# A change to a kernel

A Trainium2 kernel in raw Bass. Each change is traced through the code before it is run; then its result is given, and at the end why.

## The inputs

From the reference program:

~~~python
kernel_name = 'mk_cond_seq_d4_seqx_r4_2cd273'
~~~

The reference program's inputs, by name, type and shape:

~~~text
x: float32 [4, 512, 256]
cond_256: float32 [4, 64]
L0_cond_weight: float32 [256]
L0_cond_bias: float32 [256]
L0_cond_lin_w: float32 [256, 64]
L0_cond_lin_b: float32 [256]
L1_cond_Wd: float32 [128, 256]
L1_cond_bd: float32 [128]
L1_cond_Wu: float32 [256, 128]
L1_cond_bu: float32 [256]
L1_cond_Wdd: float32 [32768, 64]
L1_cond_bdd: float32 [32768]
L1_cond_Wdu: float32 [32768, 64]
L1_cond_bdu: float32 [32768]
L2_cond_norm_w: float32 [256, 64]
L2_cond_up_w: float32 [2048, 256]
L2_cond_down_w: float32 [256, 1024]
L3_cond_attn_gamma_w: float32 [256, 64]
L3_cond_attn_beta_w: float32 [256, 64]
L3_cond_W_q: float32 [256, 256]
L3_cond_W_k: float32 [256, 256]
L3_cond_W_v: float32 [256, 256]
L3_cond_W_o: float32 [256, 256]
L3_cond_attn_alpha_w: float32 [256, 64]
L3_cond_ffn_gamma_w: float32 [256, 64]
L3_cond_ffn_beta_w: float32 [256, 64]
L3_cond_gate_w: float32 [1024, 256]
L3_cond_hidden_w: float32 [1024, 256]
L3_cond_out_w: float32 [256, 1024]
L3_cond_out_b: float32 [256]
L3_cond_ffn_alpha_w: float32 [256, 64]
~~~

## The kernel

This version passes the check below. Parts that the changes do not touch are left out, as marked.

~~~python
from contextlib import ExitStack
import concourse.bass as bass
from concourse import mybir
F32 = mybir.dt.float32
F32R = mybir.dt.float32r
BF16 = mybir.dt.bfloat16
ACT = mybir.ActivationFunctionType
ALU = mybir.AluOpType
AX = mybir.AxisListType
B, L, D = 4, 512, 256
P = 128
C = D // P
T = L // P
CND = 64
BN = 128
FF = 1024
FT = FF // P
HID = 1024
HT = HID // P
NH, DH = 16, 16
G = 4
# ... lines 22 to 26 left out
KROWS = 3 * 32
# ... lines 28 to 31 left out
HP = 8
HALF_PIECE = 256
PIECES = 3
STAGES = 4
SLOT = 2
HALF = L // 2
# ... lines 38 to 42 left out
def build(nc, x, cond_t, cond_blk, vec_w, alpha_w, vecs, out_b, hyp_base, hyp_bias, hyp_w,
          up_w, down_w, qk_w, vo_w, gh_w, out_w, out):
    ctx = ExitStack()
    with ctx:
        def sb(name, shape, dt=F32):
            return ctx.enter_context(nc.sbuf_tensor(name, shape, dt))
        def sem(name):
            return ctx.enter_context(nc.semaphore(name))
        upw = [sb(f"upw_{p}", [P, C, 2 * FF], F32R) for p in ("hi", "lo")]
        qkw = [sb(f"qkw_{p}", [P, C, 2 * D], F32R) for p in ("hi", "lo")]
        vow = sb("vow", [P, C, 2 * D])
        ghw = [sb(f"ghw_{p}", [P, C, 2 * HID], F32R) for p in ("hi", "lo")]
        outw = [sb(f"outw_{p}", [P, HT, D], F32R) for p in ("hi", "lo")]
# ... lines 56 to 61 stand in the diff
        w_sq = sb("w_sq", [P, C])
        prm_all = sb("prm_all", [P, B, NQ])
        prm = sb("prm", [P, NQ])
        condT = sb("condT", [CND, B])
        cond_bc = sb("cond_bc", [CND, P])
        hblk = sb("hblk", [P, 32])
        alpha = sb("alpha", [P, 2 * D])
        alpha_ob = sb("alpha_ob", [P, D])
        outb = sb("outb", [P, D])
        consts = sb("consts", [P, 4])
        eps5, eps6, magic = consts[:, 0:1], consts[:, 1:2], consts[:, 2:3]
        bn = sb("bn", [P, T, 6])
        mv = sb("mv", [P, T, 2])
        stat = sb("stat", [P, 12, T])
        SD0, RS0, SS2, SD2, RS2, AM, AMC, SQ, DQ, SS, SDN, RSN = range(12)
        wstat = sb("wstat", [P, 4])
        mx = sb("mx", [P, 2, G * T])
        warm = sb("warm", [P, 1])
        rden = sb("rden", [P, T, G])
        mrow = [sb(f"mrow_{p}", [G * T, P], F32R) for p in ("hi", "lo")]
        act_both = sb("act", [P, 2 * C, L], F32R)
        act = [act_both[:, p * C:(p + 1) * C, :] for p in range(2)]
        split = sb("split", [P, 8, L], F32R)
        kst = [sb(f"kst{i}", [P, G // 2, L], F32R) for i in range(3)]
        qst = [sb(f"qst{i}", [P, G, L], F32R) for i in range(2)] + [act_both]
        inp = kst[0:2]
        vals = sb("vals", [P, T, NH, VW])
        arena = sb("arena", [P, 9216])
        dn_s = [split[:, 4 + p, :] for p in range(2)]
        hyp_s = [split[:, 6 + p, :] for p in range(2)]
        qk_s = [[split[:, 4 * p + n, :] for n in range(4)] for p in range(2)]
        hh_s = [[split[:, 2 * p + n, :] for n in range(2)] for p in range(2)]
        def keys_of(g):
            return kst[(g + 2) % 3]
        def cut(first_col, columns, **dims):
            v = arena[:, first_col:first_col + columns]
            if not dims:
                return v
            names = " ".join(dims)
            first = list(dims)[:-1]
            return v.rearrange(f"p ({names}) -> p {names}", **{k: dims[k] for k in first})
        probs = cut(0, 4096, r=2, i=G, n=L)
        hbuf = cut(0, 2048, r=2, f=FF)
        q16 = cut(5120, 1024).bitcast(BF16).rearrange("p (r f) -> p r f", r=2)
        fT = cut(2048, 1024, c=C, n=L)
        gl = cut(3072, 1024, r=2, n=512)
        dn_f = cut(3072, 512)
        squares = {"L2": cut(2048, 1024, t=T, d=D), "attention": cut(3072, 1024, t=T, d=D),
                   "SwiGLU": cut(5120, 1024, t=T, d=D)}
        sg = cut(0, 1024, r=2, n=L)
        hh = cut(1024, 1024, r=2, n=L)
        x_tok = cut(4096, 1024, t=T, d=D)
        x2T = cut(5120, 1024, c=C, n=L)
        otok = cut(5120, 1024, t=T, d=D)
        x2_tok = x_tok
        x4_tok = cut(6144, 1024, t=T, d=D)
        x3_tok = cut(7168, 1024, t=T, d=D)
        xn3 = cut(0, 1024, t=T, d=D)
        xn4 = cut(8192, 1024, t=T, d=D)
        oS = cut(8192, 1024, r=2, n=L)
        qT8 = cut(8192, 1024).bitcast(BF16).rearrange("p (r f n) -> p r f n", r=2, f=FT)
        oT = cut(6144, 1024, c=C, n=L)
        tmpz = cut(0, 1024, t=T, d=D)
        piece = cut(0, 3072, r=PIECES, g=4, n=HALF_PIECE)
        vecw_in = [x2T[0:CND, 0, :], x2T[0:CND, 1, :], vow[0:CND, 1, :]]
        down_in = hypw[:, :, :].rearrange("p b n -> p (b n)")
# ... lines 128 to 133 stand in the diff
        psum = ctx.enter_context(nc.psum_tensor("psum", [P, 8, 512], F32))
        bank = [psum[:, i, :] for i in range(8)]
        first_dn = bank[6]
        small_in, params_in, hblk_in, vow_in, stage_in, down_sem, piece_in, hyp_moved, x_in = (
            [sem("small_in"), sem("params_in"), sem("hblk_in"), sem("vow_in"), [sem(f"stage_in{i}") for i in range(STAGES)], sem("down_in_s"),
             [sem(f"piece_in{i}") for i in range(PIECES)], sem("hyp_moved"), sem("x_in")])
        hyp_stored = [sem("hyp_stored0"), sem("hyp_stored1")]
        keys_free = sem("keys_free")
        queries_in = [sem(f"queries_in{i}") for i in range(3)]
        keys_in = [sem(f"keys_in{i}") for i in range(3)]
        hblk_set = sem("hblk_set")
        act_zero, keys_ones = sem("act_zero"), sem("keys_ones")
# ... lines 146 to 151 stand in the diff
        e_half, e_piece = sem("pe_half"), sem("pe_piece")
        (e_prm, e_wsum, e_alpha, e_l0T, e_down, e_up, e_x2tok, e_vg, e_qT, e_y, e_n1T, e_qk, e_v,
         e_max, e_maxT, e_score, e_pvk, e_oT, e_onT, e_wo, e_n2T, e_gh, e_out) = [
            sem("pe_" + n) for n in ("prm wsum alpha l0T down up x2tok vg qT y n1T qk v max maxT score "
                                     "pvk oT onT wo n2T gh out").split()]
        (a_tanh, a_hyp, a_whi, a_sd0, a_x1, a_dn, a_h2, a_x2tok, a_ss2, a_sd2, a_gelu, a_round, a_qT, a_ss3,
         a_sd3, a_h3, a_qk, a_v, a_mrow, a_p, a_o, a_onT, a_ss4, a_sd4, a_h4, a_silu) = [
            sem("act_" + n) for n in ("tanh hyp whi sd0 x1 dn h2 x2tok ss2 sd2 gelu round qT ss3 sd3 h3 qk v "
# ... lines 160 to 174 stand in the diff
        FIRST_MAX = G * T + LEAD
        def max_tiles(g, k):
# ... lines 177 to 182 stand in the diff
        SMALL = 4
        block = ctx.enter_context(nc.Block())
        @block.sync
        def _(sp):
            def load(p):
                m, s, col = p // (2 * HP), p % (2 * HP) // 2, p % 2 * HALF_PIECE
                if p >= PIECES:
                    sp.wait_ge(e_piece, p - PIECES + 1)
                sp.dma_start(piece[:, p % PIECES, :, :],
                             hyp_w[m].rearrange("p (g s n) -> p g s n", g=4, s=HP)[:, :, s, col:col + HALF_PIECE]
                             ).then_inc(piece_in[p % PIECES], 16)
            def fetch(m):
                for hf in range(2):
                    sp.wait_ge(hyp_stored[hf], 16 * 4 * (m + 1) * HP // SLOT // 2)
                if m == 0:
                    sp.wait_ge(d_downq, 1)
                    for r in range(C):
                        sp.dma_start(hypw[:, :, r * BN:(r + 1) * BN],
                                     hyp_out[0, 4 * r:4 * r + 4, :].rearrange("b (p n) -> p b n", p=P)
                                     ).then_inc(hyp_moved, 16)
                else:
                    for first, last, moved in ((0, 1, hyp_moved), (1, B, hyp_rest)):
                        for r in range(2):
                            sp.dma_start(hypw[CND * r:CND * r + CND, first:last, D:2 * D],
                                         hyp_out[1, 4 * r + first:4 * r + last, :]
                                         .rearrange("b (p n) -> p b n", p=CND)).then_inc(moved, 16)
            sp.dma_start(hblk[:, 0:8], cond_blk).then_inc(hblk_in, 16)
            load(0)
            sp.dma_start(condT[:, :], cond_t).then_inc(params_in, 16)
            sp.dma_start(vec[:, :], vecs).then_inc(params_in, 16)
            for i in range(3):
                sp.dma_start(vecw_in[i], vec_w[:, 512 * i:512 * i + 512]).then_inc(params_in, 16)
            for p in range(1, 2 * NPIECE):
                load(p)
                if p == 2:
                    sp.dma_start(x_tok[:, :, :], x[0:L, :].rearrange("(t p) d -> p t d", p=P)
                                 ).then_inc(x_first, 16)
                if p == 4:
                    sp.dma_start(alpha[:, :], hyp_base).then_inc(small_in, 16)
                    sp.dma_start(bias_in, hyp_bias).then_inc(small_in, 16)
                if p == 6:
                    sp.dma_start(down_in, down_w).then_inc(down_sem, 16)
# ... lines 225 to 237 stand in the diff
                if g == 2:
                    sp.wait_ge(act_zero, b + 1)
                for k, part in enumerate((0, 1, 0)):
                    for e in range(2):
                        src = split[32 * g + DH * e:32 * g + DH * e + DH, 4 * part:4 * part + 2, :]
                        dst = qst[g % 3][32 * k + DH * e:32 * k + DH * e + DH, e::2, :]
                        sp.dma_start(dst.bitcast(F32), src.bitcast(F32)).then_inc(queries_in[g % 3], 16)
            def maxima_rows(b, g):
                for k, ready in enumerate((a_mrow, d_mrow)):
                    sp.wait_ge(ready, b * NG + g + 1)
                    dst = qst[g % 3][KROWS + k:KROWS + k + 1, :, :].rearrange("p i (t n) -> p (i t) n", t=T)
                    sp.dma_start(dst.bitcast(F32), mrow[k][:, :].bitcast(F32)).then_inc(rows_in, 16)
            def batch(b, last):
                if not last:
                    sp.wait_ge(d_x3, b * T + T)
                    sp.dma_start(x_tok[:, :, :], x[bass.ds(b * L + L, L), :].rearrange("(t p) d -> p t d", p=P)
                                 ).then_inc(x_in, 16)
                sp.wait_ge(a_qk, b * 4 + 2)
                sp.wait_ge(d_qk, b * 4 + 2)
                for g in range(3):
                    stack_q(b, g)
                maxima_rows(b, 0)
                maxima_rows(b, 1)
                stack_q(b, 3)
                maxima_rows(b, 2)
                maxima_rows(b, 3)
                sp.wait_ge(d_outs, b * 2 + 2)
                sp.dma_start(out[bass.ds(b * L, L), :].rearrange("(t p) d -> p t d", p=P), x4_tok[:, :, :]
                             ).then_inc(out_done, 16)
            with sp.Fori(0, B - 1) as b:
                batch(b, False)
            batch(B - 1, True)
            sp.wait_ge(out_done, 16 * B + 16)
        POOL_READY = 6
        @block.gpsimd
        def _(pool):
# ... lines 274 to 284 left out
            def stack_k(b, g):
# ... lines 286 to 288 left out
                    pool.sem_inc(keys_free, 1)
                for k, part in enumerate((0, 0, 1)):
                    src = split[32 * g:32 * g + 32, 4 * part + 2:4 * part + 4, :]
                    pool.dma_start(keys_of(g)[32 * k:32 * k + 32, :, :].bitcast(F32), src.bitcast(F32)
                                   ).then_inc(keys_in[g % 3], 16)
            def load_stage(n):
# ... lines 295 to 305 stand in the diff
                pool.wait_ge(e_vg, b * 8 + 1)
                pool.sem_inc(keys_free, 1)
                pool.memset(qst[2][:, :, :].bitcast(F32), 0.0).then_inc(act_zero, 1)
                pool.wait_ge(act_zero, b + 1)
                pool.wait_ge(a_qk, b * 4 + 4)
                pool.wait_ge(d_qk, b * 4 + 4)
# ... lines 312 to 319 left out
        def _(s):
            def tanh():
                s.wait_ge(e_prm, 1)
# ... lines 323 to 325 left out
            def store(h):
                m, k = h * SLOT // HP, h * SLOT % HP
                s.wait_ge(a_hyp, SLOT * (h + 1))
                for g in range(4):
                    col = (g * HP + k) * 512
                    s.dma_start(hyp_out[m, :, col:col + SLOT * 512],
                                hy[32 * g:32 * g + 8, h % 2, :, :].rearrange("p s n -> p (s n)")
                                ).then_inc(hyp_stored[h % 2], 16)
            def hyp(n):
                s.wait_ge(e_piece, 2 * (n + 1))
                h = n // SLOT
                if h >= 2:
                    s.wait_ge(hyp_stored[h % 2], 16 * 4 * (h // 2))
                s.activation(hy[:, h % 2, n % SLOT, :], bank[HYP_BANK[n % 3]], ACT.Copy,
                             scale=HYP_SCALE).then_inc(a_hyp, 1)
                if n % SLOT == SLOT - 1:
# ... lines 342 to 348 stand in the diff
                s.activation(dst, src, ACT.Copy).then_inc(a_whi, 1)
            def affine(b, done, src, cols, col_s, col_b, hi, signal, full=fT):
                for k in range(2):
                    for c in range(C):
                        if k == 0 and done is not None:
                            s.wait_ge(done, b * C + c + 1)
                        scale = w_sq[:, c:c + 1] if col_s is None else prm[:, col_s + c:col_s + c + 1]
                        to = (hi if k == 0 else full)[:, c, cols]
                        s.activation(to, src(c), ACT.Identity, scale=scale,
                                     bias=prm[:, col_b + c:col_b + c + 1]).then_inc(signal, 1)
            def half_affine(b, h, done, bank_no, col_s, col_b, hi, signal):
                s.wait_ge(done, b * 2 + h + 1)
                affine(b, None, lambda c: bank[bank_no][:, HALF * c:HALF * c + HALF],
                       slice(HALF * h, HALF * h + HALF), col_s, col_b, hi, signal)
            def square(tiles, src, spare, ss, signal):
                for t in tiles:
                    s.activation(spare[:, t, :], src[:, t, :], ACT.Square,
# ... lines 366 to 375 left out
            def front_bottleneck(f, full=dn_f):
                s.wait_ge(e_down, f + 1)
                for dst in (dn_s[0], full):
                    s.activation(dst, bank[4], ACT.Relu, bias=vec[:, V_BD:V_BD + 1]).then_inc(a_dn, 1)
# ... lines 380 to 385 left out
                    s.wait_ge(e_x2tok, f * 2 + k + 1)
                    s.activation(x2_tok[:, 2 * k:2 * k + 2, :].rearrange("p t d -> p (t d)"), bank[4 + k],
                                 ACT.Copy).then_inc(a_x2tok, 1)
            def front_rms(f):
                s.wait_ge(a_x2tok, f * 2 + 2)
# ... lines 391 to 397 stand in the diff
                                 bias=magic).then_inc(a_round, 1)
                def qt(t):
                    s.wait_ge(e_qT, b * T + t + 1)
                    if t >= 2:
                        s.wait_ge(e_y, b * T + t - 1)
                    s.activation(qT8[:, t % 2, :, :].rearrange("p f n -> p (f n)"), bank[4].bitcast(BF16),
                                 ACT.Copy).then_inc(a_qT, 1)
                s.wait_ge(d_rs2, b + 1)
                for t in range(T):
                    for j in range(2):
                        n = 2 * t + j
                        s.wait_ge(e_vg, b * 8 + n + 1)
                        if n >= 2:
                            s.wait_ge(d_h, b * 8 + n - 1)
                        s.activation(gl[:, n % 2, :], bank[2 * (n % 2) + 1], ACT.Gelu,
# ... lines 413 to 426 stand in the diff
                s.wait_ge(d_x3, b * T + 4)
                square((3,), x3_tok, squares["attention"], SS, a_ss3)
                s.wait_ge(a_ss3, b * T + 4)
                root(slice(2, 4), SS, SDN, a_sd3)
                half_affine(b, 1, e_n1T, 1, Q_GA, Q_BA, inp[0], a_h3)
# ... lines 432 to 473 left out
                if not last:
                    deviation(b + 1)
                for h in range(2):
                    s.wait_ge(d_x4, b * 2 + h + 1)
                    square((2 * h, 2 * h + 1), x4_tok, squares["SwiGLU"], SS, a_ss4)
# ... lines 479 to 482 left out
                for f in range(HT):
                    s.wait_ge(e_gh, b * HT + f + 1)
                    if f >= 2:
                        s.wait_ge(d_hh, b * (3 * HT) + 3 * (f - 2) + 1)
                    s.activation(sg[:, f % 2, :], bank[2 * (f % 2)], ACT.Silu).then_inc(a_silu, 1)
                    if f == 1 and not last:
                        front_x1(b + 1)
                    if f == 3 and not last:
                        front_bottleneck(b + 1)
                    if f == 6 and not last:
                        front_h2(b + 1)
                    if f == 7 and not last:
                        front_rms(b + 1)
            s.wait_ge(params_in, 16 * 5)
            ns = 0
            for n in range(NPIECE):
                hyp(n)
                if n == AT_PARAMS:
                    tanh()
                if n == AT_STATS:
                    deviation(0)
                if n == AT_TURN:
# ... lines 505 to 516 stand in the diff
        def _(v):
            count = [0]
            def step(ins):
                count[0] += 1
                ins.then_inc(chain, 1)
                v.wait_ge(chain, count[0])
# ... lines 523 to 526 left out
            def target():
                v.wait_ge(small_in, 16 * SMALL)
                v.scalar_tensor_tensor(base[:, :], bias_in, HYP_SCALE, base[:, :], ALU.mult,
                                       ALU.add).then_inc(d_base, 1)
            def absolute_sum():
                v.wait_ge(down_sem, 16)
                v.tensor_reduce(wstat[:, 0:1], down_in, AX.X, ALU.add, apply_absolute_value=True).then_inc(d_wabs, 1)
            def ternary():
                v.wait_ge(e_wsum, 1)
                step(v.tensor_scalar(wstat[:, 1:2], bank[3][:, 0:1], 1.0 / (FF * D), 1e-5, ALU.mult, ALU.max))
                step(v.reciprocal(wstat[:, 2:3], wstat[:, 1:2]))
                step(v.tensor_scalar(down_in, down_in, wstat[:, 2:3], MAGIC, ALU.mult, ALU.add))
# ... lines 539 to 541 left out
            def parameters():
                for c in range(C):
                    w, bias = vec[:, V_W + c:V_W + c + 1], vec[:, V_BIAS + c:V_BIAS + c + 1]
                    b0 = prm_all[:, :, Q_B0 + c]
                    step(v.tensor_scalar(b0, b0, bias, w, ALU.add, ALU.mult))
                    step(v.tensor_scalar(b0, b0, bias, None, ALU.add))
                    step(v.tensor_scalar(prm_all[:, :, Q_S2 + c], bank[0][:, 4 * (C + c):4 * (C + c) + 4], 1.0, None,
                                         ALU.add))
                for k in range(8):
                    v.tensor_copy(prm_all[:, :, Q_GA + k], bank[0][:, 4 * (2 * C + k):4 * (2 * C + k) + 4])
# ... lines 552 to 558 stand in the diff
            def subtract(lo, full, hi, signal):
                v.tensor_tensor(lo, full, hi, ALU.subtract).then_inc(signal, 1)
            def lo_parts(count, ready, hi, lo, signal, cols=slice(0, L), full=fT):
                for c in range(C):
                    v.wait_ge(ready, count * (2 * C) + C + c + 1)
                    subtract(lo[:, c, cols], full[:, c, cols], hi[:, c, cols], signal)
            def front_stats(f, first=None):
                if first is not None:
                    v.wait_ge(first, 16)
                else:
                    v.wait_ge(x_in, f * 16)
                for t in range(T):
                    v.bn_stats(bn[:, t, :], x_tok[:, t, :]).then_inc(d_bn, 1)
                v.wait_ge(d_bn, f * T + T)
# ... lines 573 to 576 left out
            def front_params(f):
# ... lines 578 to 580 left out
                v.reciprocal(stat[:, RS0, :], stat[:, SD0, :]).then_inc(d_rs0, 1)
            def front_norm(f):
                v.wait_ge(d_rs0, f + 1)
                for t in range(T):
                    v.tensor_scalar(x_tok[:, t, :], x_tok[:, t, :], mv[:, t, 0:1], stat[:, RS0, t:t + 1],
                                    ALU.subtract, ALU.mult).then_inc(d_xn, 1)
# ... lines 587 to 591 left out
            def first_weights(m):
                cols = slice(D * m, D * m + D)
                v.wait_ge(hyp_moved, 16 * 2 * (m + 1))
                v.wait_ge(d_base, 1)
                v.tensor_tensor(hypw[:, 0, cols], hypw[:, 0, cols], base[:, cols], ALU.add).then_inc(d_hyps, 1)
                v.wait_ge(d_hyps, m + 1)
# ... lines 598 to 600 left out
            def other_weights():
                v.wait_ge(hyp_rest, 16 * 2)
                for b in range(1, B):
                    v.tensor_tensor(hypw[:, b, :], hypw[:, b, :], base[:, :], ALU.add).then_inc(d_hyps, 1)
                v.wait_ge(d_hyps, B + 1)
# ... lines 606 to 608 left out
            def front_x2(f, c, full=fT):
                v.wait_ge(e_up, f * C + c + 1)
                v.scalar_tensor_tensor(x2T[:, c, :], bank[5 - c], vec[:, V_BU + c:V_BU + c + 1],
                                       full[:, c, :], ALU.add, ALU.add).then_inc(d_x2, 1)
            def front_h2(f):
                for c in range(C):
                    v.wait_ge(a_h2, f * C + c + 1)
                    v.scalar_tensor_tensor(inp[1][:, c, :], x2T[:, c, :], prm[:, Q_S2 + c:Q_S2 + c + 1],
                                           inp[0][:, c, :], ALU.mult, ALU.subtract).then_inc(d_h2, 1)
# ... lines 618 to 624 stand in the diff
                    v.wait_ge(a_round, b * T + t + 1)
                    if t >= 2:
                        v.wait_ge(e_qT, b * T + t - 1)
                    v.tensor_scalar(q16[:, t % 2, :], hbuf[:, t % 2, :], MAGIC, 127.0, ALU.subtract,
                                    ALU.min).then_inc(d_q, 1)
                def down_out(t):
                    v.wait_ge(e_y, b * T + t + 1)
                    v.wait_ge(d_dq, b * T + t + 1)
                    v.scalar_tensor_tensor(x3_tok[:, t, :], bank[5 + t % 2][:, 0:D], stat[:, DQ, t:t + 1],
                                           x2_tok[:, t, :], ALU.mult, ALU.add).then_inc(d_x3, 1)
                def alphas():
                    v.wait_ge(e_alpha, b + 1)
# ... lines 637 to 642 stand in the diff
                        v.wait_ge(a_gelu, b * 8 + n + 1)
                        if t >= 2 and j == 0:
                            v.wait_ge(d_q, b * T + t - 1)
                        v.scalar_tensor_tensor(hbuf[:, t % 2, 512 * j:512 * j + 512], bank[2 * (n % 2)],
                                               stat[:, RS2, t:t + 1], gl[:, n % 2, :], ALU.mult,
                                               ALU.mult).then_inc(d_h, 1)
                        if j == 0 and t >= 1:
# ... lines 650 to 655 stand in the diff
                                    ).then_inc(d_am, 1)
                    v.wait_ge(d_am, b * T + t + 1)
                    v.tensor_scalar(amc, am, 1e-5, 1.0 / 127.0, ALU.max, ALU.mult).then_inc(d_amc, 1)
                    v.wait_ge(d_amc, b * T + t + 1)
                    v.reciprocal(sq, amc).then_inc(d_scale, 1)
                    v.tensor_scalar(dq, amc, wstat[:, 1:2], None, ALU.mult).then_inc(d_dq, 1)
                    if t >= 2:
                        down_out(t - 2)
                def norm(k, h, src, xn, rooted, signal):
                    v.wait_ge(rooted, b * 2 + h + 1)
                    v.reciprocal(stat[:, RSN, 2 * h:2 * h + 2], stat[:, SDN, 2 * h:2 * h + 2]).then_inc(d_rsn, 1)
                    v.wait_ge(d_rsn, b * 4 + 2 * k + h + 1)
                    for t in (2 * h, 2 * h + 1):
                        v.tensor_scalar(xn[:, t, :], src[:, t, :], stat[:, RSN, t:t + 1], None,
                                        ALU.mult).then_inc(signal, 1)
                down_out(T - 2)
                quantised(T - 1)
                norm(0, 0, x3_tok, xn3, a_sd3, d_xn3)
                lo_parts(b * 2, a_h3, inp[0], inp[1], d_h3, slice(0, HALF))
                down_out(T - 1)
                norm(0, 1, x3_tok, xn3, a_sd3, d_xn3)
                lo_parts(b * 2 + 1, a_h3, inp[0], inp[1], d_h3, slice(HALF, L))
                for n in range(4):
                    v.wait_ge(a_qk, b * 4 + n + 1)
                    v.scalar_tensor_tensor(qk_s[1][n], bank[QK_BANK[n]], SCALE if n < 2 else 1.0,
                                           qk_s[0][n], ALU.mult, ALU.subtract).then_inc(d_qk, 1)
# ... lines 682 to 687 left out
                def maxima_lo(g):
                    v.wait_ge(a_mrow, b * NG + g + 1)
                    v.scalar_tensor_tensor(mrow[1][:, :], bank[7][0:G * T, 0:P], -1.0, mrow[0][:, :], ALU.mult,
                                           ALU.subtract).then_inc(d_mrow, 1)
                def heads_out(g):
                    o = bank[7].rearrange("p (t i w) -> p t i w", t=T, i=G)
                    v.wait_ge(e_oT, b * NG + g + 1)
                    v.reciprocal(rden[:, :, :], o[:, :, :, DH]).then_inc(d_rden, 1)
                    v.wait_ge(d_rden, b * NG + g + 1)
                    v.tensor_tensor(otok[:, :, G * DH * g:G * DH * (g + 1)].rearrange("p t (i w) -> p t i w", i=G),
                                    o[:, :, :, 0:DH], rden[:, :, :].unsqueeze(3).to_broadcast([P, T, G, DH]),
                                    ALU.mult).then_inc(d_on, 1)
# ... lines 700 to 704 left out
                for g in range(NG):
                    for k in range(T * G):
                        while u < max_tiles(g, k):
                            maxima(u)
                            u += 1
                        if g + 1 < NG and k == TURN_MAX[g] + 1:
                            maxima_lo(g + 1)
                        if k == TURN_HEADS and g >= 1:
                            heads_out(g - 1)
# ... lines 714 to 727 stand in the diff
                for h in range(2):
                    lo_parts(b * 2 + h, a_h4, act[0], act[1], d_h4, slice(HALF * h, HALF * h + HALF))
                v.wait_ge(d_x4, b * 2 + 2)
                v.tensor_tensor(x3_tok[:, :, :], x4_tok[:, :, :],
                                alpha_ob[:, :].unsqueeze(1).to_broadcast([P, T, D]), ALU.add).then_inc(d_ob, 1)
                for f in range(HT):
                    v.wait_ge(a_silu, b * HT + f + 1)
                    v.tensor_tensor(hh[:, f % 2, :], sg[:, f % 2, :], bank[2 * (f % 2) + 1], ALU.mult
                                    ).then_inc(d_hh, 1)
                    v.wait_ge(d_hh, b * (3 * HT) + 3 * f + 1)
                    if f >= 2:
                        v.wait_ge(e_out, b * HT + f - 1)
                    v.tensor_copy(hh_s[0][f % 2], hh[:, f % 2, :]).then_inc(d_hh, 1)
                    v.wait_ge(d_hh, b * (3 * HT) + 3 * f + 2)
                    subtract(hh_s[1][f % 2], hh[:, f % 2, :], hh_s[0][f % 2], d_hh)
                    if not last:
# ... lines 744 to 758 left out
                both = alpha[:, D:2 * D].unsqueeze(1).to_broadcast([P, 2, D])
                for h in range(2):
                    pair = slice(2 * h, 2 * h + 2)
                    v.tensor_tensor(tmpz[:, pair, :], bank[6 + h].rearrange("p (t d) -> p t d", t=2), both,
                                    ALU.mult).then_inc(d_ff, 1)
                    v.wait_ge(d_ff, b * 2 + h + 1)
                    v.tensor_tensor(x4_tok[:, pair, :], tmpz[:, pair, :], x3_tok[:, pair, :], ALU.add
                                    ).then_inc(d_outs, 1)
                if not last:
                    front_rms(b + 1)
            v.sem_inc(out_done, 16)
            ns = 0
            for n in range(NPIECE):
                if n == AT_PARAMS:
# ... lines 773 to 780 left out
                if n == AT_TURN:
                    lo_parts(0, a_x1, inp[0], inp[1], d_x1, full=x2T)
                    absolute_sum()
                if n == AT_WSUM + 1:
                    ternary()
                if n == AT_DOWN - 1:
# ... lines 787 to 793 stand in the diff
            front_x2(0, 0, x2T)
            front_x2(0, 1, x2T)
# ... lines 796 to 802 stand in the diff
        def _(pe):
            def parameters():
                pe.wait_ge(params_in, 16 * 5)
                for k in range(12):
                    ins = pe.matmul(bank[0][:, 4 * k:4 * k + 4], vecw_in[k // 4][:, P * (k % 4):P * (k % 4) + P], condT[:, :],
                                    start=True, stop=True)
                ins.then_inc(e_prm, 1)
# ... lines 810 to 813 left out
            def hyp(n):
                if n >= 3:
                    pe.wait_ge(a_hyp, n - 2)
                for p in (2 * n, 2 * n + 1):
                    pe.wait_ge(piece_in[p % PIECES], 16 * (p // PIECES + 1))
                    col = p % 2 * HALF_PIECE
                    for g in range(4):
                        ins = pe.matmul(bank[HYP_BANK[n % 3]][32 * g:32 * g + 32, col:col + HALF_PIECE],
                                        hblk[:, :], piece[:, p % PIECES, g, :], start=True, stop=True,
                                        tile_position=(0, 32 * g))
                    ins.then_inc(e_piece, 1)
            def product(dst, lhs, rhs, chunks, start=True, stop=True, skip=False, lo_ready=None):
                terms = [(c, a, 0) for c in chunks for a in (0, 1)] + [(c, 0, 1) for c in chunks]
                for n, (c, a, z) in enumerate(terms):
# ... lines 828 to 830 left out
                    ins = pe.matmul(dst, lhs(a, c), rhs(z, c), start=start and n == 0,
                                    stop=stop and n == len(terms) - 1, skip_group_check=skip)
                return ins
            def turn(b, ready, signal, banks, src):
                for c in range(C):
                    for t in range(T):
                        if c == 0:
                            pe.wait_ge(ready, b * T + t + 1)
                        ins = pe.transpose(banks[c][:, P * t:P * t + P], src[:, t, P * c:P * c + P], ident[:, :])
                    ins.then_inc(signal, 1)
            def turn_half(b, h, ready, signal, dst, src):
                for t in (2 * h, 2 * h + 1):
                    pe.wait_ge(ready, b * T + t + 1)
                    for c in range(C):
                        col = HALF * c + P * (t % 2)
                        ins = pe.transpose(dst[:, col:col + P], src[:, t, P * c:P * c + P], ident[:, :])
# ... lines 847 to 849 left out
            def front_down(f, first=False):
                pe.wait_ge(d_hyp, 1 if first else f + 2)
# ... lines 852 to 859 left out
                            lambda a, c: dn_s[a], range(1)).then_inc(e_up, 1)
            def front_x2tok(f):
                pe.wait_ge(d_x2, f * C + C)
                for k in range(2):
                    for t in (2 * k, 2 * k + 1):
                        for c in range(C):
# ... lines 866 to 872 stand in the diff
                    if t == 0:
                        pe.wait_ge(a_x2tok, b * 2 + 2)
                    else:
                        pe.wait_ge(a_qT, b * T + t)
                    for f in range(FT):
                        ins = pe.transpose(bank[4].bitcast(BF16)[:, P * f:P * f + P],
# ... lines 879 to 888 left out
                for t in range(T):
                    for j in range(2):
# ... lines 891 to 893 left out
                        for k in range(2):
                            col = k * FF + 512 * j
                            ins = product(bank[2 * (n % 2) + k], lambda a, c: inp[a][:, c, P * t:P * t + P],
                                          lambda a, c: upw[a][:, c, col:col + 512], range(C))
# ... lines 898 to 905 left out
                        turn_q(t - 1)
                down(T - 2)
                def project(h, n):
                    cols = slice(HALF * h, HALF * h + HALF)
                    product(bank[QK_BANK[n]][:, cols], lambda a, c: qkw[a][:, c, P * n:P * n + P],
# ... lines 911 to 916 stand in the diff
                            ins = pe.matmul(bank[5 + h][:, D * (t % 2):D * (t % 2) + D],
                                            fT[:, c, P * t:P * t + P], vow[:, c, 0:D],
                                            start=(c == 0), stop=(c == C - 1))
                    ins.then_inc(e_v, 1)
                turn_q(T - 1)
# ... lines 922 to 978 left out
                def turn_out(c):
                    pe.wait_ge(d_on, b * NG + 2 * (c + 1))
                    for t in range(T):
                        ins = pe.transpose(bank[0][:, P * t:P * t + P], otok[:, t, P * c:P * c + P], ident[:, :])
                    ins.then_inc(e_onT, 1)
# ... lines 984 to 991 stand in the diff
                for u in range(FIRST_MAX):
                    max_tile(u)
                    if u == G * T + 1:
                        turn_max(0)
                u = FIRST_MAX
                for g in range(NG):
                    for k in range(T * G):
                        while u < max_tiles(g, k):
# ... lines 1000 to 1023 left out
                pe.wait_ge(a_h4, b * 8 + 2)
                def swiglu_out(f):
                    pe.wait_ge(d_hh, b * (3 * HT) + 3 * f + 3)
                    for t in range(T):
                        ins = product(bank[6 + t // 2][:, (t % 2) * D:(t % 2 + 1) * D],
                                      lambda a, c: hh_s[a][f % 2][:, P * t:P * t + P],
# ... lines 1030 to 1035 stand in the diff
                    for h in range(2) if f == 0 else (None,):
                        if h == 1:
                            pe.wait_ge(a_h4, b * 8 + 6)
                        cols = slice(0, L) if h is None else slice(HALF * h, HALF * h + HALF)
                        for k in range(2):
                            col = k * HID + P * f
                            ins = product(bank[2 * (f % 2) + k][:, cols], lambda a, c: ghw[a][:, c, col:col + P],
# ... lines 1043 to 1047 left out
                    if not last:
# ... lines 1049 to 1059 left out
            for n in range(NPIECE):
                hyp(n)
                if n == AT_PARAMS:
                    parameters()
                    pe.wait_ge(pool_ready, POOL_READY)
                if n == AT_TURN:
                    front_turn(0)
                if n == AT_WSUM:
                    weight_sum()
                if n == AT_DOWN:
# ... lines 1070 to 1078 stand in the diff
    import numpy as np
    import concourse.bacc as bacc
    from concourse.bass_utils import run_bass_kernel_spmd as run
    a = {k: np.asarray(v) for k, v in inputs.items()}
    def chunked(w):
        return w.T.reshape(w.shape[1] // P, P, w.shape[0]).transpose(1, 0, 2)
# ... lines 1085 to 1104 left out
    arrays = {
        "x": a["x"].reshape(B * L, D), "cond_t": cond_t, "cond_blk": cond_blk, "vec_w": vec_w,
# ... lines 1107 to 1110 left out
        "vo_w": np.concatenate([chunked(a["L3_cond_W_" + k]) for k in "vo"], axis=2),
# ... lines 1112 to 1118 left out
    args.append(nc.dram_tensor("out_x", (B * L, D), F32, kind="ExternalOutput").ap())
    build(nc, *args)
    r = run(nc, [arrays], core_ids=[0])
    return r.results[0]["out_x"].reshape(B, L, D)
~~~

## The check

Each version is built for the chip and then run in the instruction-level simulator with its race detector on. The run must end, and the outputs must be finite and agree with the reference within bounds. A version can fail by a data race, a semaphore race, a deadlock, NaN or inf, wrong values, a read of memory that it has not written, or a refusal by the build. The simulator fills memory that was never written with NaN and refuses most reads of bytes that still belong to an earlier tile. The race detector takes semaphore waits and drains, with what follows from them, as order. Queue order serves between TensorE's matmuls and transposes, except in the row-tile case below; on another engine it does not order a compute instruction's write after an earlier compute instruction's read, whatever the distance. It also counts as data races, when nothing orders them, two engines on one PSUM bank and 32-partition quadrant, reads included; two matmuls from different row tiles of one tiling mode into one bank and quadrant; and two Pool instructions in which different Q7 cores both read or both write the same 16 partitions, the cores being counted from each operand's start partition. A wait on an engine's compute instruction covers its earlier compute instructions. Most reads of SBUF or PSUM bytes last written under another tensor's name are refused, padding included.

## Change 1, to the kernel above

~~~diff
--- before.py
+++ after.py
@@ -56,6 +56,7 @@
         downq = sb("downq", [P, FT, D], BF16)
         hypw = sb("hypw", [P, B, 2 * D])
         alphaw = sb("alphaw", [CND, 2 * D])
+        wo_alpha = sb("wo_alpha", [P, C, D])
         ident = sb("ident", [P, P])
         ident16 = sb("ident16", [P, P], BF16)
         vec = sb("vec", [P, 9])
@@ -128,6 +129,7 @@
         bias_in = vow[:, 0, :]
         hy = cut(6144, 2048, h=2, s=2, n=512)
         stage = [cut(col, 512) for col in (3072, 3584, 8192, 8704)]
+        late_stage = [cut(col, 512) for col in (2048, 2560, 6144, 6656)]
         ones = alpha_ob[:, 0:P]
         base = alpha
         hyp_out = nc.dram_tensor("hyp_out", (2, 8, HP * 4 * 512), F32, kind="Internal").ap()
@@ -146,6 +148,7 @@
         rows_in, out_done = sem("rows_in"), sem("out_done")
         pool_ready = sem("pool_ready")
         x_first, hyp_rest = sem("x_first_in"), sem("hyp_rest")
+        d_woalpha = sem("dve_wo_alpha")
         d_held, d_whi = sem("dve_held"), sem("dve_whi")
         chain = sem("dve_chain")
         pchain = sem("pool_chain")
@@ -160,15 +163,16 @@
                                       "mrow p o onT ss4 sd4 h4 silu").split()]
         (d_const, d_wabs, d_downq, d_wlo, d_prm, d_base, d_hyp, d_batch, d_mv, d_xn, d_x1, d_dn, d_x2, d_h2,
          d_rs2, d_h, d_scale, d_q, d_x3, d_xn3, d_h3, d_qk, d_max, d_mrow, d_on, d_onT, d_x4, d_xn4, d_h4,
-         d_hh, d_outs, d_hyps, d_bn, d_rs0, d_alpha, d_am, d_amc, d_dq, d_rsn, d_rden, d_wo, d_ob, d_ff) = [
+         d_hh, d_outs, d_hyps, d_bn, d_rs0, d_alpha, d_am, d_amc, d_dq, d_rsn, d_rden, d_ob, d_ff) = [
             sem("dve_" + n) for n in ("const wabs downq wlo prm base hyp batch mv xn x1 dn x2 h2 rs2 h scale q "
                                       "x3 xn3 h3 qk max mrow on onT x4 xn4 h4 hh outs hyps bn rs0 alpha am amc dq rsn "
-                                      "rden wo ob ff").split()]
+                                      "rden ob ff").split()]
         splits = []
         for src, dst, per in ((up_w, upw, 2 * FF), (qk_w, qkw, 2 * D), (gh_w, ghw, 2 * HID)):
             for c in range(C):
                 for n in range(0, per, 512):
                     splits.append((src[:, c, n:n + 512], dst[0][:, c, n:n + 512], dst[1][:, c, n:n + 512]))
+        LATE = 2 * C * FF // 512 + C
         for f in range(0, HT, 2):
             splits.append(tuple(w[:, f:f + 2, :] for w in (out_w, *outw)))
         NU = NG * G * T
@@ -177,6 +181,8 @@
             n = G * T * g + k + 1
             return min(NU, FIRST_MAX + n + min(n, 10) // 2)
         NSPLIT = len(splits)
+        def staged(n):
+            return (stage if n < LATE else late_stage)[n % STAGES]
         NPIECE = 2 * HP
         HYP_BANK = (1, 2, 7)
         AT_PARAMS, AT_STATS, AT_TURN, AT_WSUM, AT_DOWN = 1, 3, 4, 6, 12
@@ -225,13 +231,12 @@
                 if p == 8:
                     sp.dma_start(alphaw[:, :], alpha_w).then_inc(small_in, 16)
                     sp.dma_start(outb[:, :], out_b.partition_broadcast(P)).then_inc(small_in, 16)
-                if p == 20:
-                    sp.wait_ge(d_base, 1)
-                    sp.wait_ge(e_prm, 1)
-                    sp.dma_start(vow[:, :, :], vo_w).then_inc(vow_in, 16)
                 if p == 2 * (AT_DOWN - 1):
                     fetch(0)
             fetch(1)
+            sp.wait_ge(d_base, 1)
+            sp.wait_ge(e_prm, 1)
+            sp.dma_start(vow[:, :, :], vo_w).then_inc(vow_in, 16)
             def stack_q(b, g):
                 if g >= 3:
                     sp.wait_ge(e_score, b * (NG * T * G) + T * G * (g - 2))
@@ -295,11 +300,16 @@
                 if n >= STAGES:
                     pool.wait_ge(d_wlo, n - STAGES + 1)
                 src = splits[n][0]
-                dst = stage[n % STAGES]
+                dst = staged(n)
                 if len(src.shape) == 3:
                     dst = dst.rearrange("p (a b) -> p a b", b=src.shape[2])
                 pool.dma_start(dst, src).then_inc(stage_in[n % STAGES], 16)
-            for n in range(NSPLIT):
+            for n in range(LATE):
+                load_stage(n)
+            for i in range(2):
+                pool.wait_ge(hyp_stored[i], 16 * 4 * NPIECE // SLOT // 2)
+            pool.wait_ge(e_piece, 2 * NPIECE)
+            for n in range(LATE, NSPLIT):
                 load_stage(n)
             pool.wait_ge(pool_ready, POOL_READY)
             with pool.Fori(0, B) as b:
@@ -342,7 +352,7 @@
                     store(h)
             def weights(n):
                 s.wait_ge(stage_in[n % STAGES], 16 * (n // STAGES + 1))
-                src = stage[n % STAGES]
+                src = staged(n)
                 dst = splits[n][1]
                 if len(dst.shape) == 3:
                     src = src.rearrange("p (a b) -> p a b", b=dst.shape[2])
@@ -391,7 +401,11 @@
                 square(range(T), x2_tok, squares["L2"], SS2, a_ss2)
                 s.wait_ge(a_ss2, f * T + T)
                 root(slice(0, T), SS2, SD2, a_sd2)
-            def batch(b, last):
+            def late_weights(n):
+                for k in (LATE + 2 * n, LATE + 2 * n + 1):
+                    if k < NSPLIT:
+                        weights(k)
+            def batch(b, last, first=False):
                 def rounded(t):
                     s.wait_ge(d_scale, b * T + t + 1)
                     s.activation(hbuf[:, t % 2, :], hbuf[:, t % 2, :], ACT.Identity, scale=stat[:, SQ, t:t + 1],
@@ -413,14 +427,16 @@
                                      scale=stat[:, RS2, t:t + 1]).then_inc(a_gelu, 1)
                         if j == 0 and t >= 1:
                             rounded(t - 1)
+                        if first:
+                            late_weights(n)
                     if t >= 1:
                         qt(t - 1)
                 rounded(T - 1)
                 s.wait_ge(d_x3, b * T + 2)
                 square((0, 1), x3_tok, squares["attention"], SS, a_ss3)
-                qt(T - 1)
                 s.wait_ge(a_ss3, b * T + 2)
                 root(slice(0, 2), SS, SDN, a_sd3)
+                qt(T - 1)
                 s.wait_ge(d_x3, b * T + 3)
                 square((2,), x3_tok, squares["attention"], SS, a_ss3)
                 half_affine(b, 0, e_n1T, 0, Q_GA, Q_BA, inp[0], a_h3)
@@ -505,12 +521,13 @@
                     front_x1(0, x2T)
                 if n == AT_DOWN:
                     front_bottleneck(0, first_dn)
-                while ns < min(NSPLIT, (n + 1) * NSPLIT // (NPIECE - 1)) and n >= AT_PARAMS:
+                while ns < min(LATE, n * LATE // (NPIECE - 4)):
                     weights(ns)
                     ns += 1
             front_h2(0)
             front_rms(0)
-            with s.Fori(0, B - 1) as b:
+            batch(0, False, first=True)
+            with s.Fori(1, B - 1) as b:
                 batch(b, False)
             batch(B - 1, True)
         @block.vector
@@ -552,7 +569,7 @@
                 step(v.tensor_tensor(w_sq[:, :], vec[:, V_W:V_W + C], vec[:, V_W:V_W + C], ALU.mult))
             def weights(n):
                 v.wait_ge(a_whi, n + 1)
-                src, (_, hi, lo) = stage[n % STAGES], splits[n]
+                src, (_, hi, lo) = staged(n), splits[n]
                 if len(hi.shape) == 3:
                     src = src.rearrange("p (a b) -> p a b", b=hi.shape[2])
                 v.tensor_tensor(lo, src, hi, ALU.subtract).then_inc(d_wlo, 1)
@@ -618,7 +635,11 @@
             def front_rms(f):
                 v.wait_ge(a_sd2, f + 1)
                 v.reciprocal(stat[:, RS2, :], stat[:, SD2, :]).then_inc(d_rs2, 1)
-            def batch(b, last):
+            def late_weights(n):
+                for k in (LATE + 2 * n, LATE + 2 * n + 1):
+                    if k < NSPLIT:
+                        weights(k)
+            def batch(b, last, first=False):
                 v.tensor_copy(cond_bc[:, :], condT[:, bass.ds(b, 1)].to_broadcast([CND, P])).then_inc(d_prm, 1)
                 v.wait_ge(d_rs2, b + 1)
                 def quantised(t):
@@ -637,6 +658,11 @@
                     v.tensor_copy(alpha[:, :], bank[7]).then_inc(d_alpha, 1)
                     v.wait_ge(d_alpha, b + 1)
                     v.tensor_tensor(alpha_ob[:, :], alpha[:, D:2 * D], outb[:, :], ALU.mult)
+                    if first:
+                        v.wait_ge(vow_in, 16)
+                    v.tensor_tensor(wo_alpha[:, :, :], vow[:, :, D:2 * D],
+                                    alpha[:, 0:D].unsqueeze(1).to_broadcast([P, C, D]), ALU.mult
+                                    ).then_inc(d_woalpha, 1)
                 for t in range(T):
                     for j in range(2):
                         n = 2 * t + j
@@ -650,6 +676,8 @@
                             quantised(t - 1)
                         if n == 3:
                             alphas()
+                        if first:
+                            late_weights(n)
                     v.wait_ge(d_h, b * 8 + 2 * t + 2)
                     am, amc, sq, dq = [stat[:, k, t:t + 1] for k in (AM, AMC, SQ, DQ)]
                     v.tensor_reduce(am, hbuf[:, t % 2, :], AX.X, ALU.max, apply_absolute_value=True
@@ -714,14 +742,10 @@
                         if k == 4 and g == NG - 1 and not last:
                             front_stats(b + 1)
                 heads_out(NG - 1)
-                both = alpha[:, 0:D].unsqueeze(1).to_broadcast([P, 2, D])
                 for h in range(2):
                     pair = slice(2 * h, 2 * h + 2)
                     v.wait_ge(e_wo, b * 2 + h + 1)
-                    v.tensor_tensor(tmpz[:, pair, :], bank[1 + h].rearrange("p (t d) -> p t d", t=2), both,
-                                    ALU.mult).then_inc(d_wo, 1)
-                    v.wait_ge(d_wo, b * 2 + h + 1)
-                    v.tensor_tensor(x4_tok[:, pair, :], tmpz[:, pair, :], x3_tok[:, pair, :], ALU.add
+                    v.tensor_tensor(x4_tok[:, pair, :], bank[1 + h].rearrange("p (t d) -> p t d", t=2), x3_tok[:, pair, :], ALU.add
                                     ).then_inc(d_x4, 1)
                 for h in range(2):
                     norm(1, h, x4_tok, xn4, a_sd4, d_xn4)
@@ -787,7 +811,7 @@
                     first_weights(0)
                 if n == AT_DOWN:
                     front_bottleneck(0, first_dn)
-                while ns < min(NSPLIT, (n + 1) * NSPLIT // (NPIECE - 1)) and n >= AT_PARAMS:
+                while ns < min(LATE, n * LATE // (NPIECE - 4)):
                     weights(ns)
                     ns += 1
             first_weights(1)
@@ -796,7 +820,8 @@
             front_h2(0)
             front_rms(0)
             other_weights()
-            with v.Fori(0, B - 1) as b:
+            batch(0, False, first=True)
+            with v.Fori(1, B - 1) as b:
                 batch(b, False)
             batch(B - 1, True)
         @block.tensor
@@ -866,7 +891,7 @@
                             ins = pe.transpose(bank[4 + k][:, (t % 2) * D + P * c:(t % 2) * D + P * c + P],
                                                x2T[:, c, P * t:P * t + P], ident[:, :])
                     ins.then_inc(e_x2tok, 1)
-            def batch(b, last):
+            def batch(b, last, first=False):
                 pe.wait_ge(d_h2, b * C + C)
                 def turn_q(t):
                     pe.wait_ge(d_q, b * T + t + 1)
@@ -911,6 +936,8 @@
                             lambda a, c: inp[a][:, c, cols], range(C),
                             lo_ready=(d_h3, b * 4 + 2 * h + 2) if n == 0 else None
                             ).then_inc(e_half if h == 0 else e_qk, 1)
+                if first:
+                    pe.wait_ge(vow_in, 16)
                 def values(h):
                     for t in (2 * h, 2 * h + 1):
                         for c in range(C):
@@ -984,8 +1011,9 @@
                 def attention_out(t, c):
                     if t == 0 and c == 0:
                         pe.wait_ge(a_onT, b * C + 1)
+                        pe.wait_ge(d_woalpha, b + 1)
                     ins = pe.matmul(bank[1 + t // 2][:, D * (t % 2):D * (t % 2) + D], oT[:, c, P * t:P * t + P],
-                                    vow[:, c, D:2 * D], start=(c == 0 and t % 2 == 0), stop=(c == C - 1),
+                                    wo_alpha[:, c, :], start=(c == 0 and t % 2 == 0), stop=(c == C - 1),
                                     skip_group_check=True)
                     if c == C - 1 and t % 2 == 1:
                         ins.then_inc(e_wo, 1)
@@ -1030,6 +1058,8 @@
                                       lambda a, c: outw[a][:, f, :], range(1),
                                       start=(f == 0 and t % 2 == 0), stop=(f == HT - 1), skip=True)
                     ins.then_inc(e_out, 1)
+                if first:
+                    pe.wait_ge(d_wlo, NSPLIT)
                 for f in range(HT):
                     if f >= 2:
                         pe.wait_ge(d_hh, b * (3 * HT) + 3 * (f - 2) + 1)
@@ -1070,9 +1100,9 @@
                     front_down(0, first=True)
             front_up(0)
             front_x2tok(0)
-            pe.wait_ge(vow_in, 16)
-            pe.wait_ge(d_wlo, NSPLIT)
-            with pe.Fori(0, B - 1) as b:
+            pe.wait_ge(d_wlo, LATE)
+            batch(0, False, first=True)
+            with pe.Fori(1, B - 1) as b:
                 batch(b, False)
             batch(B - 1, True)
 def kernel(**inputs):
~~~

### Trace

1. Hunks in order.
- New SBUF tensor `wo_alpha` [128, 2, 256] F32, 2 KiB per partition.
- `late_stage`: four 512-column cuts of `arena` at 2048, 2560, 6144 and 6656.
- Semaphore `d_woalpha` is added and `d_wo` removed.
- `LATE` and `staged(n)` split the weight staging into early and late parts.
- SP: the `vow` load moves from p == 20 to after `fetch(1)`.
- Pool: loads 0..LATE-1, then waits on `hyp_stored` and `e_piece`, then the remaining loads.
- ACT, DVE: `weights` uses `staged`; `late_weights` runs inside a peeled batch 0; prologue pacing changes; ACT's `qt(T - 1)` moves after a `root`.
- DVE: `alphas` writes `wo_alpha`; the attention output loses its multiply through `tmpz`.
- PE: waits on `vow_in` and `d_wlo` move and a wait on `d_woalpha` is added; `wo_alpha` becomes the moving operand of `attention_out`.

2. Counts. `up_w` gives C * 2048/512 = 8 entries, `qk_w` gives 2, `gh_w` gives 8, `out_w` gives 4, so NSPLIT = 22. LATE = 2*2*1024//512 + 2 = 10. The name `LATE` is set after the first three groups and before `out_w` is appended, but it is a formula, so entries 10..21 are `gh_w` and `out_w`. Late entry 10 takes index 10 % 4 = 2 (column 6144), 11 takes 3 (6656), 12 takes 0 (2048), 13 takes 1 (2560). Entry 14 returns to 6144.

3. Prologue pacing: `while ns < min(LATE, n * LATE // (NPIECE - 4))` with NPIECE = 16 is n*10//12. At n = 1 it is 0, at n = 6 it is 5, at n = 12 it is 10. All ten early entries are therefore split by n = 12 on ACT and DVE alike, and `d_wlo` reaches 10 before the loop ends. PE's `pe.wait_ge(d_wlo, LATE)` before batch 0 is met.

4. Pool's gate. `hyp_stored[i]` is awaited at 16*4*16//2//2 = 256. There are 8 stores, four per half, each of 4 DMAs worth 16: 256 exactly. `e_piece` is awaited at 32, and `hyp(n)` on PE gives two per n for 16 trips: 32. So `hy` (6144..8191) has been read out in full by the stores and `piece` (0..3071) has been read in full by the matmuls. Entries 10 and 11 into 6144..7167 are ordered after `hy`; entries 12 and 13 into 2048..3071 are ordered after `piece`.

5. Is anything else using 2048..3071 in the window when entries 12 and 13 arrive? The tensors on that range are `fT = cut(2048, 1024, ...)` and `squares["L2"] = cut(2048, 1024, t=T, d=D)`. For batch 0 the front half passes `x2T` as `full`: `front_x1(0, x2T)`, `front_x2(0, 0, x2T)`, so `fT` is avoided there. But `front_rms(0)` on ACT contains `square(range(T), x2_tok, squares["L2"], SS2, a_ss2)`, and `square` does `s.activation(spare[:, t, :], src[:, t, :], ACT.Square, ...`. With t = 0..3 it writes arena columns 2048..2303, 2304..2559, 2560..2815 and 2816..3071.

6. Order of those writes against the DMAs. Entry 12 is issued after `pool.wait_ge(d_wlo, 9)`, `hyp_stored` 256 and `e_piece` 32; entry 13 after `d_wlo` 10. None of these follows `front_rms(0)`: `d_wlo` 10 comes at n = 12, the stores come from `hyp`, and `e_piece` 32 comes from PE's last `hyp`. ACT calls `front_rms(0)` only after its prologue loop, behind `s.wait_ge(a_x2tok, f * 2 + 2)`. So Pool does not wait for the squares.

7. In the other direction, does ACT wait for the DMAs before the squares? The wait `s.wait_ge(stage_in[n % STAGES], 16 * (n // STAGES + 1))` for entry 12 is in `late_weights(1)`, k = 12 and 13, inside `batch(0, ...)`, which comes after `front_rms(0)`. The waits leading to the squares are `a_x2tok`, and behind it `e_x2tok`, `d_x2`, `e_up`, all from the front half. DVE's prologue waits `a_whi` only for entries 0..9. None of them covers `stage_in[0]` at 64 or `stage_in[1]` at 64.

8. So the DMA writes of entries 12 and 13 and four ACT writes touch the same bytes with no order. If a DMA lands first, Square overwrites a `gh_w` chunk before it is split; if it lands later, only the unread squares are lost. The Trainium skill states that engines synchronize only through semaphores, so nothing implicit settles it. Both are certain to execute on every run, and the detector works on order.

9. The same range later: `half_affine` writes `fT` in batch 0 behind `d_x3` at 3. `down_out(2)`, the third `d_x3`, follows the t-loop on DVE, after `late_weights(5)`, which splits k = 20 and 21. This one closes on `s.wait_ge(d_x3, b * T + 3)`.

10. Late columns 6144..7167: `x4_tok` and `oT` are written in the attention part, after `d_qk` and so after DVE's t-loop. These close.

11. Could batch 0 hang? Entry 14 needs `d_wlo` 11, given by `late_weights(0)`. Entry 21 needs 18, given by k = 17 in `late_weights(3)`. ACT reaches k = 18 only at n = 4. Every load needs an earlier split, so the chain advances. Pool's batch loop starts after its last load is issued, and the stacking it serves comes after the t-loop. The moved `qt(T - 1)` now follows a `root` that waits only on `a_ss3` at 2, which ACT itself has raised. No cycle appears.

12. `wo_alpha`: DVE reads `vow` behind `vow_in` 16 and `alpha` behind `d_alpha`; PE waits `d_woalpha` b + 1 before the first matmul. The next batch's write follows DVE's own `e_wo` waits, which come after the PE reads. Scaling output columns of the weight equals scaling the product, so the removed multiply is algebraically equivalent. The new operands are SBUF F32, legal for DVE and for PE's moving side. The DVE addition now reads one PSUM and one SBUF input, which is allowed.

13. `vow` load: `bias_in` is covered by `d_base` and `vecw_in[2]` by `e_prm`. Its consumers wait for `vow_in` in `alphas` and before `values`. This closes.

14. Weighing: the only fault found is the unordered overlap of late entries 12 and 13 with `squares["L2"]` in `front_rms(0)`, present on every schedule. Corrupted `gh_w` chunks could follow as wrong values, but the race should be met first. Forecast: a data race in the arena at columns 2048..3071 between Pool's stage DMAs and ACT's Square writes.

Verdict before the run: it fails with a data race (chance of passing: 4 in 100).

### Result

The version failed with a data race.

~~~text
RaceCondition: Single-core race (core 0)
WRITE(arena) without proper synchronization with prior op WRITE(arena) that updates stage_in0 to 64, but this WRITE only waited on stage_in0 >= 48. The prior op is SDMA packets on SWDGE queue 0 (qPoolDynamic) engines 0,1,2,3,4,5,6,7,8,9,10,11,12,13,14,15 (#12 on engine 0).
Prior Instruction I-313 :  PL DMACopy wait:S[dve_wlo]>=9 out=[dt.float32@arena_set+2048:[[9216, 128], [1, 512]]] in=[dt.float32@in_gh_w_set+1024:[[4096, 128], [1, 512]]] queue=qPoolDynamic mode=Copy oob_is_err=True cce_op=AluOpType.bypass single_packet=False ant_dge_precooked=False  update:S[stage_in0]+=16
Current Instruction I-513 : ACT Activation wait:S[act_x2tok]>=2 out=[dt.float32@arena_set+2048:[[9216, 128], [1, 256]], dt.float32@stat_set+8:[[48, 128], [1, 1]]] in=[dt.float32@arena_set+4096:[[9216, 128], [1, 256]], 0, 1, 0] func=ActivationFunctionType.Square  update:S[act_ss2]++1
~~~

## Trying a fix

Steps 5 to 8 already found this fault: I-313 is late entry 12, behind `dve_wlo` 9, and I-513 is ACT's first L2 Square, which covers only `stage_in0` 48 where 64 is needed. A repair must order entries 12 and 13 after all four Squares.

~~~diff
--- before.py
+++ after.py
@@ -311,4 +311,6 @@
             pool.wait_ge(e_piece, 2 * NPIECE)
             for n in range(LATE, NSPLIT):
+                if n == LATE + 2:
+                    pool.wait_ge(a_ss2, T)
                 load_stage(n)
             pool.wait_ge(pool_ready, POOL_READY)
~~~

Count 4 on `a_ss2` comes from the last Square of `front_rms(0)`, so entries 12 and 13, and all later loads, follow those writes; entries 10 and 11 can still load earlier. ACT needs no late entry before that Square, so no printed wait forms a cycle. No memory is added. The residual risk is a second race that this one hid, in the left-out attention lines or around `wo_alpha`, though the printed waits there close. Chance of passing: 80 in 100.

The patched version passed the check.

The pass confirms that Pool's wait for `a_ss2` at T orders loads 12 and 13 after the four Squares; the patched version was not run on a chip. The patch cures the fault and keeps `late_stage`. It gives up the overlap of loads 12 and 13 with `front_rms(0)` and what precedes it, while loads 10 and 11 may still run ahead. Load 14 and those behind it lose none of that overlap: load 14 already waited for `d_wlo` at 11, which needs ACT's part of `late_weights(0)`, after `front_rms(0)`. The same wait could stand in `load_stage`, under the same test of `n`. The "must" of the try was too strict: load 12 shares columns only with the Squares of t = 0 and 1, and staging columns that the Squares do not touch would also remove this race.

## Why change 1 failed

The rule that decides the case is the message's: a write over bytes that a DMA writes must, through waits or drains and what follows from them, either follow that DMA's completion (here its full count) or be complete before the DMA is issued. The Trainium skill's architecture page calls unsynchronized access to the same memory a real hazard.

Before the change, `stage` lay at 3072, 3584, 8192 and 8704, clear of `squares["L2"]`.

A chip could be harmed: a Square that lands after the DMA destroys a `gh_w` chunk before its split.

The trace in hindsight. Steps 5 to 8 decided it and hold: they found the shared columns and showed that neither side waits for the other.

Step 5's list of the tensors on 2048..3071 is incomplete: `probs = cut(0, 4096, ...)` lies over those columns too, as does `piece`, which step 4 covers. The verdict does not rest on that list.

Load 13 against the Squares of t = 2 and 3 is the same fault; the message names only load 12's pair, and the patched version is free of both. Its pass also settles, for the simulator, the doubts about deadlock, `wo_alpha` and the moved `vow` load. Step 11 spoke of `root`, whose body is left out.

To carry over. When weight staging moves into other columns of a shared arena and runs later, list every view of those columns, scratch outputs included, and check that each read or write in the new window is ordered, directly or through other waits or drains, either after the load's full count or before the load is issued. A write that comes after the load must also follow the last read of what it loaded.
